# Spectral token features, sixteen-head attention, and a top-two expert layer

A Trainium2 kernel in raw Bass, and a series of changes to it. Each change is traced through the code, then its result is given.

The kernel runs three stages, `features`, `attention` and `experts`, each with its own buffers and with one instruction stream per engine. `features` turns token frames into spectral magnitudes; `attention` walks eight sequences with a prologue, a first body, a `Fori` over the middle ones and a last body, and passes products through a ring of `NB` = 3 PSUM banks. `experts` builds one-hot matrices for 64 token tiles in 8 groups of `TG` = 8, sums them on the tensor engine into a slot-to-token table, gathers token rows by that table, runs eight experts two at a time in units of 256 slots, and mixes two expert outputs per token. Within a stage, only semaphores order the engines: a producer increments on completion, and a reader or the next writer of a reused buffer waits for a count. Two-slot buffers such as `tile_hot`, `tb` and `xT` are reused under such counts.

## The inputs

The reference program's inputs, by name, type and shape:

~~~text
x: int32 [8, 1024]
L0_tok_emb_table: float32 [64, 179]
L0_tok_proj_w: float32 [77, 2112]
L0_tok_proj_b: float32 [77]
L0_tok_window: float32 [64]
L0_attn_Wq: float32 [256, 256]
L0_attn_bq: float32 [256]
L0_attn_Wk: float32 [256, 256]
L0_attn_bk: float32 [256]
L0_attn_Wv: float32 [256, 256]
L0_attn_bv: float32 [256]
L0_attn_Wo: float32 [256, 256]
L0_attn_bo: float32 [256]
L0_ffn_w_router: float32 [8, 256]
L0_ffn_w_gate: float32 [512, 256]
L0_ffn_w_down: float32 [8, 256, 512]
~~~

## The kernel

This version passes the check below. Parts that the changes do not touch are left out, as marked.

~~~python
import concourse.bass as bass
from concourse import mybir
from contextlib import ExitStack
F32 = mybir.dt.float32
BF16 = mybir.dt.bfloat16
I32 = mybir.dt.int32
U32 = mybir.dt.uint32
ALU = mybir.AluOpType
ACT = mybir.ActivationFunctionType
AX = mybir.AxisListType
B, T, V, D = 8, 1024, 64, 256
P = 128
NT = T // P
NFFT, NFRAME, NFREQ = 64, 17, 33
DEMB = 179
DST = D - DEMB
BF = B * NFRAME
NH, HD, HALF = 16, 16, 8
GH, NG = 4, 4
NE, HID, CAP = 8, 512, 1280
NTOK = B * T
NTILE = NTOK // P
NSLOT = NE * CAP
SCALE = HD ** -0.5
EPS = 1e-5
STACK = 6 * HD
VW = 32
# ... lines 28 to 30 left out
HEAD_TILES = [
# ... lines 32 to 37 left out
PV_ORDER = [
# ... lines 39 to 44 left out
NSTEP = len(HEAD_TILES)
STEPS = NG * NSTEP
TILES_OF_STEP = [4, 4, 4, 4, 2]
TILES_OF_GROUP = sum(TILES_OF_STEP)
# ... lines 49 to 61 left out
MAXB = max_banks()
MAX_FROM, MAX_TILES = 3, 13
# ... lines 64 to 67 left out
POST_USES = {(2, k): [("aT", k)] for k in range(4)} | {(3, k): [("wo", k)] for k in range(4)} \
    | {(11, k): [("x2T", k)] for k in range(4)} | {(12, 0): [("logit", 0)]}
QK_ORDER = (4, 5, 0, 1, 6, 7, 2, 3)
PRE_USES = {(1, k): [("emb", k)] for k in range(4)} | {(6, k): [("xT", k)] for k in range(4)} \
    | {(7 + k // 4, k % 4): [("qk", QK_ORDER[k])] for k in range(8)} \
    | {(9, k): [("v", 2 * k), ("v", 2 * k + 1)] for k in range(2)}
ROTARY = dict(zip([(s, k) for s in range(8, 14) for k in range(TILES_OF_STEP[s % NSTEP])],
                  [2, 2, 1, 1, 3, 2, 2, 2, 2, 1, 1, 1, 1, 1, 1, 1, 1, 1, 1, 1, 1, 1]))
STORES = {(9, 1): (1, 0), (10, 0): (0, 0), (12, 0): (1, 1), (14, 0): (0, 1)}
def extra_uses(s, k, pre, post):
    return (PRE_USES.get((s, k), []) if pre else []) + (POST_USES.get((s, k), []) if post else [])
def max_range(s, k, pre):
    g, t = divmod(s, NSTEP)
    if g + 1 == NG and not pre:
        return 0, range(0)
    n = sum(TILES_OF_STEP[:t]) + k
    return g + 1, range(max_quota(n - 1) if n else 0, max_quota(n))
def max_turned(s, k, pre):
    g, t = divmod(s, NSTEP)
    return g + 1 if (t, k) == (NSTEP - 1, 1) and (g + 1 < NG or pre) else None
def turns_of(s, post):
    g, t = divmod(s, NSTEP)
    out = []
# ... lines 91 to 94 left out
    return out
def copied_in(s, post):
    return turns_of(s + 1, post)
def body_uses(pre, post):
    r = []
    for s in range(STEPS):
# ... lines 101 to 108 left out
SEGMENTS = {
# ... lines 110 to 117 left out
ACT_USES = ("emb", "xT", "qk", "aT", "x2T")
NB = 3
# ... lines 120 to 124 left out
class Ring:
    def __init__(self, segment, b=0):
# ... lines 127 to 135 left out
        else:
            self.start = tuple(b * m + (p + f - m) for p, f, m in zip(pro, first, mid))
    def filled(self, use):
        return self.start[0] + self.at[use] + 1
    def freed(self, use):
        _, a, v = counts(self.uses[:self.at[use] + 1])
        return (True, self.start[1] + a) if by_act(use) else (False, self.start[2] + v)
def build(nc, ins, out):
# ... lines 144 to 146 left out
    with top:
        def dram(name, shape, dt):
            return nc.dram_tensor(name, shape, dt, kind="Internal").ap()
# ... lines 150 to 157 left out
        for name, shape, dt in (("zcat", [P, B, DST], F32), ("logits", [P, NTILE, NE], F32),
                                ("ident", [P, P], F32), ("b16", [P, 5, P], BF16),
                                ("iota", [P, V + 2 + NE + P], F32)):
            keep[name] = top.enter_context(nc.sbuf_tensor(name, shape, dt))
# ... lines 162 to 164 left out
def wait_for(eng, sem, value):
    if not isinstance(value, int) or value > 0:
        eng.wait_ge(sem, value)
def features(nc, scratch, keep, x_frames, pw, window, c_dft, c_ident, c_mask, c_iota):
    ctx = ExitStack()
    with ctx:
        def sb(name, shape, dt=F32):
            return ctx.enter_context(nc.sbuf_tensor(name, shape, dt))
        def sem(name):
            return ctx.enter_context(nc.semaphore(name))
        PER = 7
        groups = [(a, min(PER, BF - a)) for a in range(0, BF, PER)]
        W = 2 * NFREQ
# ... lines 178 to 191 left out
        bank = [ctx.enter_context(nc.psum_tensor(f"f_bank{i}", [P, 512], F32)) for i in range(2)]
        zbank = ctx.enter_context(nc.psum_tensor("zbank", [P, 512], F32))
        tbank = [ctx.enter_context(nc.psum_tensor(f"tbank{i}", [P, 512], F32)) for i in range(2)]
# ... lines 195 to 200 left out
        with nc.Block() as block:
            @block.sync
            def _(sp):
                for dst, src in ((xf_i[:], x_frames), (keep["iota"][:], c_iota), (win[:], window),
                                 (dft[:], c_dft), (keep["ident"][:], c_ident)):
                    sp.dma_start(dst, src).then_inc(loaded, 16)
                sp.dma_start(masks[:], c_mask).then_inc(consts_in, 16)
                sp.dma_start(pw_sb[:], pw).then_inc(consts_in, 16)
                sp.wait_ge(zero_set, 1)
                sp.dma_start(scratch["yslot"][NSLOT:NSLOT + P, :], zero[:]).then_inc(zero_out, 16)
                sp.wait_ge(zero_out, 16)
                sp.wait_ge(consts_in, 32)
            @block.vector
            def _(dve):
                nc.vector.memset(zero[:], 0.0).then_inc(zero_set, 1)
                dve.wait_ge(loaded, 80)
                nc.vector.tensor_copy(xf[:], xf_i[:]).then_inc(ids_float, 1)
                nc.vector.tensor_scalar(dftw[:], dft[:], win[:, 0:1], None, ALU.mult).then_inc(window_on, 1)
                dve.wait_ge(ids_float, 1)
                for n in range(len(groups) + 1):
                    if n < len(groups):
                        a, k = groups[n]
                        if n >= 2:
                            dve.wait_ge(spectrum_done, n - 1)
                        nc.vector.tensor_tensor(
                            onehot[:, n % 2, 0:k, :],
                            xf[:, a:a + k].unsqueeze(2).to_broadcast([NFFT, k, V]),
                            iota[0:NFFT].unsqueeze(1).to_broadcast([NFFT, k, V]),
                            ALU.is_equal).then_inc(onehot_made, 1)
                    if n >= 1:
                        a, k = groups[n - 1]
                        dve.wait_ge(squared, n)
                        nc.vector.tensor_tensor(power[:, a:a + k, :], square[:, (n - 1) % 2, 0:k, 0:NFREQ],
                                                square[:, (n - 1) % 2, 0:k, NFREQ:W], ALU.add).then_inc(powered, 1)
                dve.wait_ge(consts_in, 32)
                nc.vector.tensor_copy(keep["b16"][:], masks[:]).then_inc(masks_kept, 1)
                dve.wait_ge(z_done, 1)
                nc.vector.tensor_copy(zT[:], zbank[0:DST, 0:BF]).then_inc(z_copied, 1)
                for b in range(B):
                    dve.wait_ge(z_turned, b + 1)
                    nc.vector.tensor_copy(keep["zcat"][V:V + NFRAME, b, :],
                                          tbank[b % 2][0:NFRAME, 0:DST]).then_inc(z_kept, 1)
            @block.scalar
            def _(act):
                for n, (a, k) in enumerate(groups):
                    act.wait_ge(spectrum_done, n + 1)
                    if n >= 2:
                        act.wait_ge(powered, n - 1)
                    nc.scalar.activation(square[:, n % 2, 0:k, :],
                                         bank[n % 2][0:V, 0:k * W].rearrange("p (k w) -> p k w", w=W),
                                         ACT.Square).then_inc(squared, 1)
                act.wait_ge(powered, len(groups))
                nc.scalar.activation(mag[:], power[:], ACT.Sqrt).then_inc(mag_done, 1)
            @block.tensor
            def _(pe):
                pe.wait_ge(window_on, 1)
                for n, (a, k) in enumerate(groups):
                    pe.wait_ge(onehot_made, n + 1)
                    if n >= 2:
                        pe.wait_ge(squared, n - 1)
                    for i in range(k):
                        mm = nc.tensor.matmul(bank[n % 2][0:V, i * W:(i + 1) * W], onehot[:, n % 2, i, :],
                                              dftw[:], start=True, stop=True)
                    mm.then_inc(spectrum_done, 1)
                pe.wait_ge(mag_done, 1)
                pe.wait_ge(consts_in, 32)
                for f in range(NFREQ):
                    mm = nc.tensor.matmul(zbank[0:DST, 0:BF], pw_sb[:, f, :], mag[:, :, f],
                                          start=(f == 0), stop=(f == NFREQ - 1))
                mm.then_inc(z_done, 1)
                pe.wait_ge(z_copied, 1)
                for b in range(B):
                    if b >= 2:
                        pe.wait_ge(z_kept, b - 1)
                    nc.tensor.transpose(tbank[b % 2][0:NFRAME, 0:DST], zT[:, b * NFRAME:(b + 1) * NFRAME],
                                        keep["ident"][0:DST, 0:DST]).then_inc(z_turned, 1)
def attention(nc, scratch, keep, x_tok, emb, pb, wq, bq, wk, bk, wv, bv, wo, bo, wr, c_interp, c_rope):
    ctx = ExitStack()
    with ctx:
        def sb(name, shape, dt=F32):
            return ctx.enter_context(nc.sbuf_tensor(name, shape, dt))
        def sem(name):
            return ctx.enter_context(nc.semaphore(name))
        def psum(name, shape):
            return ctx.enter_context(nc.psum_tensor(name, shape, F32))
        ident = keep["ident"]
        identb, mask_q, mask_k = keep["b16"][:, 0, :], keep["b16"][:, 1, :], keep["b16"][:, 2, :]
        KE = V + NFRAME + 1
# ... lines 289 to 321 left out
        sums = sb("sums", [P, 2, 512])
        rec = sb("rec", [P, 4, GH, 1])
        attn = sb("attn", [P, NT, D])
        ring = [psum(f"ring{i}", [P, 512]) for i in range(NB)]
        st = [psum(f"st{i}", [P, T]) for i in range(2)]
        pv = psum("pv", [P, 512])
        weights_in, ids_in, set_once, e_ready = sem("weights_in"), sem("ids_in"), sem("set_once"), sem("e_ready")
        ring_filled, ring_freed_act, ring_freed_dve = sem("ring_filled"), sem("ring_freed_act"), sem("ring_freed_dve")
        stats_done, aggr_done, rstd_done, normed = ([sem(f"{n}{i}") for i in range(2)] for n in
                                                    ("stats_done", "aggr_done", "rstd_done", "normed"))
        h_out, hp_in, hp_biased, h2_out, xn2_out = sem("h_out"), sem("hp_in"), sem("hp_biased"), sem("h2_out"), sem("xn2_out")
        rot_dve, rot_pool = sem("rot_dve"), sem("rot_pool")
        parts_out = [sem("q_parts_out"), sem("k_parts_out")]
# ... lines 335 to 337 left out
        max_joined, m_hi, m_diff, m_parts, m_rows = (
            sem("max_joined"), sem("m_hi"), sem("m_diff"), sem("m_parts"), sem("m_rows"))
        rec_done, vals_in = sem("rec_done"), sem("vals_in")
        ROT = 10
        LOADS = 6
        NTILES = NG * TILES_OF_GROUP
        N_W = 13
        block = ctx.enter_context(nc.Block())
        def wait_freed(eng, rg, use):
            act_reads, n = rg.freed(use)
            wait_for(eng, ring_freed_act if act_reads else ring_freed_dve, n)
        def take(pe, rg, use):
            n = rg.at[use]
            if n >= NB:
# ... lines 352 to 355 left out
            return ring[n % NB]
        def filled(eng, rg, use):
            eng.wait_ge(ring_filled, rg.filled(use))
            return ring[rg.at[use] % NB]
        def rotary(eng, ops, rg, b, i, c, buf, rot_sem, start, n):
# ... lines 361 to 392 left out
        DVE_ROT = [(0, 0), (1, 1), (0, 1)]
        def dve_rotary(dve, rg, b, turn, n):
            i, c = DVE_ROT[turn]
            rotary(dve, nc.vector, rg, b, i, c, 0, rot_dve, ROT * (3 * b + turn), n)
        def store_parts(eng, b, i, c):
            if (i, c) == (1, 0):
                eng.wait_ge(rot_pool, ROT * (b + 1))
            else:
                eng.wait_ge(rot_dve, ROT * (3 * b + DVE_ROT.index((i, c)) + 1))
            eng.nop(nofuse=True)
            dst = scratch["parts"][bass.ds(b, 1), i, :, :, :, c * 512:(c + 1) * 512]
# ... lines 404 to 406 left out
        def _(sp):
# ... lines 408 to 413 left out
            for dst, src in w_rows:
                sp.dma_start(dst, src).then_inc(weights_in, 16)
            def rows_of(name, b):
                return scratch[name][bass.ds(b * T, T), :].rearrange("(t p) d -> p t d", p=P)
            def load_ids(rg, b):
                wait_for(sp, ring_filled, rg.start[0])
                sp.nop(nofuse=True)
                sp.dma_start(ids, x_tok[bass.ds(b, 1), :].to_broadcast([V, T])).then_inc(ids_in, 16)
            def store_h(rg, b):
                wait_freed(sp, rg, ("emb", 3))
# ... lines 424 to 497 left out
        def _(pool):
            pool.wait_ge(weights_in, 16 * N_W)
            def copy_values(rg, b, g):
                if rg:
                    wait_freed(pool, rg, ("v", 3))
                wait_for(pool, pv_done, (b - 1) * STEPS + (g + 1) * NSTEP)
                pool.nop(nofuse=True)
                nc.gpsimd.tensor_copy(vals[:, :, g * GH:(g + 1) * GH, 0:HD],
                                      vnext[:, :, g * GH:(g + 1) * GH, :]).then_inc(vals_in, 1)
            def turn_k(rg, b):
                for n in range(ROT):
                    rotary(pool, nc.gpsimd, rg, b, 1, 0, 1, rot_pool, ROT * b, n)
            def add_bias(b):
                pool.wait_ge(hp_in, 16 * (b + 1))
                nc.gpsimd.tensor_tensor(hp[:], hp[:], bo_sb[:].unsqueeze(1).to_broadcast([P, NT, D]),
                                        ALU.add).then_inc(hp_biased, 1)
            def body(b, rg, pre, post):
                if post:
                    copy_values(None, b, 3)
                    add_bias(b - 1)
                if pre:
                    turn_k(rg, b + 1)
                    for g in range(3):
                        copy_values(rg, b + 1, g)
            pool.wait_ge(set_once, 4)
            turn_k(Ring("pro"), 0)
            for g in range(NG):
                copy_values(Ring("pro"), 0, g)
            body(0, Ring("first"), True, False)
            with pool.Fori(1, B - 1) as b:
                body(b, Ring("mid", b), True, True)
            body(B - 1, Ring("last", B - 1), False, True)
            add_bias(B - 1)
        @block.scalar
        def _(act):
            def evac(rg, use, b):
                name, k = use
                src = filled(act, rg, use)[:]
                if name == "emb":
                    if k == 0:
                        wait_for(act, h_out, 16 * b)
                        wait_for(act, stats_done[0], NT * b)
                        wait_for(act, normed[0], NT * b)
                    nc.scalar.activation(h[:, 2 * k:2 * k + 2, :].rearrange("p t d -> p (t d)"), src,
                                         ACT.Copy).then_inc(ring_freed_act, 1)
                elif name == "qk":
                    i, c, half = k // 4, k // 2 % 2, k % 2
                    nc.scalar.activation(qk[:, i, half, c * 512:(c + 1) * 512], src, ACT.Identity,
                                         bias=qk_bias[:, i, half:half + 1]).then_inc(ring_freed_act, 1)
                else:
                    nc.scalar.activation(xnT[:, :, 256 * k:256 * (k + 1)], src.rearrange("p (c t) -> p c t", c=2),
                                         ACT.Copy).then_inc(ring_freed_act, 1)
            def exps(b, s, k, done):
                t = s % NSTEP
                act.wait_ge(st_done, b * NTILES + done + 1)
                if k == 0:
                    wait_for(act, pv_done, b * STEPS + s - 1)
                dst = probs[:, s % 2, k, :] if t < NSTEP - 1 else probs[:, s % 2, 2 * k:2 * k + 2, 0:512]
                src = st[done % 2][:] if t < NSTEP - 1 else st[done % 2][:].rearrange("p (h q) -> p h q", h=2)
                nc.scalar.activation(dst, src, ACT.Exp, scale=SCALE).then_inc(exp_done, 1)
            def copy_sums(b, g, half):
                if g < 0:
                    b, g = b - 1, NG - 1
                if half == 0:
                    act.wait_ge(pv_half, b * NG + g + 1)
                else:
                    act.wait_ge(pv_done, b * STEPS + (g + 1) * NSTEP)
                wait_for(act, rec_done, 2 * NG * b + 2 * g + half - 1)
                nc.scalar.activation(sums[:, half, :], pv[:], ACT.Copy).then_inc(pv_freed, 1)
            def body(b, rg, pre, post):
                done = 0
                for s in range(STEPS):
                    for k in range(TILES_OF_STEP[s % NSTEP]):
# ... lines 571 to 577 left out
                        for use in extra_uses(s, k, pre, post):
                            if by_act(use):
                                evac(rg, use, b + 1 if (s, k) in PRE_USES else b - 1)
            act.wait_ge(weights_in, 16 * N_W)
            rg = Ring("pro")
            for name in ("emb", "xT"):
# ... lines 584 to 597 left out
        def _(dve):
            nc.vector.memset(e_rhs[:], 0.0).then_inc(set_once, 1)
            nc.vector.memset(ks[STACK:STACK + 32, :, :, :], -1.0).then_inc(set_once, 1)
            nc.vector.memset(vals[:], 0.0).then_inc(set_once, 1)
            dve.wait_ge(set_once, 3)
            nc.vector.memset(vals[:, :, :, HD:HD + 1], 1.0).then_inc(set_once, 1)
            dve.wait_ge(weights_in, 16 * N_W)
            def norm_stats(rg, b, f, tiles):
                for t in tiles:
                    wait_freed(dve, rg, (("emb", "wo")[f], t // 2))
                    nc.vector.bn_stats(stats[:, f, t, :], (h, hp)[f][:, t, :]).then_inc(stats_done[f], 1)
            def deviation(b, f):
                dve.wait_ge(stats_done[f], NT * (b + 1))
# ... lines 611 to 616 left out
                def step(ins):
                    ins.then_inc(rstd_done[f], 1)
# ... lines 619 to 626 left out
                for r in range(3):
# ... lines 628 to 633 left out
                    y = rstd[:, f, r % 2]
            def normalise(rg, b, f, tiles):
                if tiles[0] == 0:
                    wait_for(dve, xn2_out, 16 * (b - 2 if f == 0 else b))
                    wait_for(dve, ring_filled, rg.filled(("xT", 3)) if f and ("xT", 3) in rg.at else rg.start[0])
                    dve.nop(nofuse=True)
                for t in tiles:
                    nc.vector.tensor_scalar(xn[:, t, :], (h, hp)[f][:, t, :], mv[:, f, t, 0:1], rstd[:, f, 0, t:t + 1],
                                            ALU.subtract, ALU.mult).then_inc(normed[f], 1)
            def embedding_operands(b):
                dve.wait_ge(ids_in, 16 * (b + 1))
                nc.vector.tensor_scalar(e_lhs[0:V, :], ids, iota_p[0:V], None, ALU.is_equal).then_inc(e_ready, 1)
                nc.vector.tensor_copy(e_rhs[V:V + NFRAME, DEMB:D],
                                      keep["zcat"][V:V + NFRAME, bass.ds(b, 1), :].rearrange("p b d -> p (b d)")
# ... lines 648 to 667 left out
            def scale_half(rg, b, g, half):
# ... lines 669 to 676 left out
                nc.vector.tensor_tensor(dst.rearrange("p t (h v) -> p t h v", h=GH), src[:, :, :, 0:HD],
                                        rec[:].to_broadcast([P, 4, GH, HD]), ALU.mult).then_inc(ring_freed_dve, 1)
            def read(rg, use, b):
                name, k = use
                bank = filled(dve, rg, use)
                if name == "v":
                    if k == 0:
                        wait_for(dve, vals_in, NG * b)
                    nc.vector.tensor_tensor(vnext[:, 2 * k:2 * k + 2], bank[:].rearrange("p (t h v) -> p t h v", t=2, h=NH),
                                            bv_sb[:].rearrange("p (h v) -> p h v", h=NH).unsqueeze(1)
                                            .to_broadcast([P, 2, NH, HD]), ALU.add).then_inc(ring_freed_dve, 1)
                elif name == "wo":
                    if k == 0:
# ... lines 690 to 695 left out
            def between(rg, b, s, k, pre, post):
# ... lines 697 to 703 left out
                    if s == 5:
                        normalise(rg, b + 1, 0, (2 * k, 2 * k + 1))
                    n = sum(ROTARY[t] for t in ROTARY if t < (s, k))
                    for m in range(n, n + ROTARY.get((s, k), 0)):
                        dve_rotary(dve, rg, b + 1, m // ROT, m % ROT)
                if post:
                    if s == 7:
                        norm_stats(rg, b - 1, 1, (2 * k, 2 * k + 1))
                    if (s, k) == (9, 1):
                        deviation(b - 1, 1)
                    if s == 10:
                        normalise(rg, b - 1, 1, (2 * k, 2 * k + 1))
            def body(b, rg, pre, post):
                for s in range(STEPS):
                    for k in range(TILES_OF_STEP[s % NSTEP]):
# ... lines 719 to 728 left out
                        scale_half(rg, b, g, half)
            rg = Ring("pro")
            embedding_operands(0)
            norm_stats(rg, 0, 0, range(NT))
            deviation(0, 0)
            normalise(rg, 0, 0, range(NT))
            for n in range(2 * ROT):
                dve_rotary(dve, rg, 0, n // ROT, n % ROT)
            for k in range(4):
                read(rg, ("v", k), 0)
            for n in range(2 * ROT, 3 * ROT):
                dve_rotary(dve, rg, 0, n // ROT, n % ROT)
            for m in range(len(MAXB)):
                maxima(rg, NG, m)
            shift(rg, -1, NG)
            body(0, Ring("first"), True, False)
            with dve.Fori(1, B - 1) as b:
# ... lines 746 to 751 left out
            norm_stats(rg, B - 1, 1, range(NT))
            deviation(B - 1, 1)
            normalise(rg, B - 1, 1, range(NT))
            read(rg, ("logit", 0), B - 1)
        @block.tensor
        def _(pe):
            pe.wait_ge(weights_in, 16 * N_W)
            pe.wait_ge(set_once, 4)
            def turn_rows(bank, k, src):
                for c in range(2):
                    for u in range(2):
                        mm = nc.tensor.transpose(bank[:, (2 * c + u) * P:(2 * c + u + 1) * P],
                                                 src[:, 2 * k + u, c * P:(c + 1) * P], ident[:])
                return mm
            def rows_product(bank, k, w_sb):
# ... lines 767 to 771 left out
                return mm
            def extra(rg, use, b):
                name, k = use
                bank = take(pe, rg, use)
                if name == "emb":
                    if k == 0:
                        pe.wait_ge(e_ready, 2 * (b + 1))
                    for u in range(2):
                        t = 2 * k + u
                        mm = nc.tensor.matmul(bank[:, u * D:(u + 1) * D], e_lhs[:, t * P:(t + 1) * P], e_rhs[:],
                                              start=True, stop=True)
                elif name in ("xT", "x2T"):
                    pe.wait_ge(normed[0 if name == "xT" else 1], NT * b + 2 * k + 2)
                    mm = turn_rows(bank, k, xn)
                elif name == "aT":
                    if k == 0:
                        wait_freed(pe, rg, ("turn", -1, 1))
                    mm = turn_rows(bank, k, attn)
                elif name == "qk":
                    i, c, half = k // 4, k // 2 % 2, k % 2
                    if k == QK_ORDER[0]:
                        wait_freed(pe, rg, ("xT", 3))
                    for ch in range(2):
                        mm = nc.tensor.matmul(bank[:], (wq_sb, wk_sb)[i][:, ch, half * P:(half + 1) * P],
                                              xnT[:, ch, c * 512:(c + 1) * 512], start=(ch == 0), stop=(ch == 1))
                elif name == "v":
                    mm = rows_product(bank, k, wv_sb)
                elif name == "wo":
                    wait_freed(pe, rg, ("aT", k))
                    mm = rows_product(bank, k, wo_sb)
                else:
                    wait_freed(pe, rg, ("x2T", 3))
                    for t in range(NT):
                        for c in range(2):
                            mm = nc.tensor.matmul(bank[:, t * NE:(t + 1) * NE], xnT[:, c, t * P:(t + 1) * P],
                                                  wr_sb[:, c, :], start=(c == 0), stop=(c == 1))
                mm.then_inc(ring_filled, 1)
# ... lines 809 to 875 left out
            def body(b, rg, pre, post):
                done = 0
                for s in range(STEPS):
                    tiles = TILES_OF_STEP[s % NSTEP]
                    for k in range(tiles):
                        score_tile(b, s, k, done)
                        done += 1
                        g, ms = max_range(s, k, pre)
                        for m in ms[:2]:
                            max_bank(rg, b, g, m)
                        if max_turned(s, k, pre) is not None:
                            max_turn(rg, b, max_turned(s, k, pre))
                        if s >= 1 or post:
                            at = (b, s - 1) if s else (b - 1, STEPS - 1)
                            if k == 1:
                                sum_step(*at, 0)
                            if k == (2 if tiles > 2 else 1):
                                sum_step(*at, 1)
                        for m in ms[2:]:
                            max_bank(rg, b, g, m)
                        for use in extra_uses(s, k, pre, post):
                            extra(rg, use, b + 1 if (s, k) in PRE_USES else b - 1)
                    for g, half in turns_of(s, post):
                        turn_half(rg, b, g, half)
            rg = Ring("pro")
            for name in ("emb", "xT"):
                for k in range(4):
                    extra(rg, (name, k), 0)
            for k in QK_ORDER:
                extra(rg, ("qk", k), 0)
            for k in range(4):
                extra(rg, ("v", k), 0)
            for m in range(len(MAXB)):
                max_bank(rg, -1, NG, m)
            max_turn(rg, -1, NG)
# ... lines 911 to 921 left out
def experts(nc, scratch, keep, wg, wd, out):
    ctx = ExitStack()
    with ctx:
        def sb(name, shape, dt=F32):
            return ctx.enter_context(nc.sbuf_tensor(name, shape, dt))
        def sem(name):
            return ctx.enter_context(nc.semaphore(name))
        def psum(name):
            return ctx.enter_context(nc.psum_tensor(name, [P, 512], F32))
        N = NTILE
# ... lines 932 to 938 left out
        selb = sb("selb", [P, N, NE], BF16)
        spare = keep["iota"][:, V + 1:V + 2]
        ecap = keep["iota"][:, V + 2:V + 2 + NE]
        NC = NSLOT // P
        TG = 8
        slot_hl = sb("slot_hl", [P, 2, N, 2], I32)
        slot_hlf = sb("slot_hlf", [P, 2, N, 2])
        place_hot = sb("place_hot", [P, 2, TG, 2, P], BF16)
        tile_hot = sb("tile_hot", [P, 2, TG, 2, 3, NC], BF16)
        token_f = sb("token_f", [P, 2, NC])
        token = sb("token", [P, NC], I32)
        c_rows = keep["iota"][:, V + 2 + NE:V + 2 + NE + P]
        NX = 8
        idx = sb("idx", [P, NX, 2], I32)
        NXS = 5
# ... lines 954 to 956 left out
        UN = 2
        NU = CAP // (UN * P)
# ... lines 959 to 966 left out
        wcol = sb("wcol", [P, NX, 2])
        tb = [psum(f"tb{i}") for i in range(2)]
        hbk = [psum(f"hbk{i}") for i in range(4)]
        yb_ = [psum(f"ybk{i}") for i in range(2)]
        w_in, tri_done, route_step = sem("w_in"), sem("tri_done"), sem("route_step")
        exp_out = sem("exp_out")
        hot_made, hot_used = sem("hot_made"), sem("hot_used")
        idx_set = sem("idx_set")
        wd_in = [sem(f"wd_in{i}") for i in range(2)]
        xs_in = [sem(f"xs_in{i}") for i in range(NXS)]
        x_turned, xT_made, hid_done, h_made = sem("x_turned"), sem("xT_made"), sem("hid_done"), sem("h_made")
        y_done, y_copied = sem("y_done"), sem("y_copied")
        y_out = [sem(f"y_out{i}") for i in range(2)]
# ... lines 980 to 988 left out
        def store_y(sp, pair, m):
            n = pair * (2 * NU) + m
            wait_for(sp, y_copied, n + 1)
            sp.dma_start(scratch["yslot"][bass.ds(n * UN * P, UN * P), :].rearrange("(t p) d -> p t d", p=P),
                         ys[:, m % 2, :].rearrange("p (t d) -> p t d", t=UN)).then_inc(y_out[m % 2], 16)
        @block.vector
        def _(dve):
            def step(ins):
                count[0] += 1
                ins.then_inc(route_step, 1)
                dve.wait_ge(route_step, count[0])
# ... lines 1000 to 1070 left out
            for gr in range(N // TG):
                ts = slice(gr * TG, (gr + 1) * TG)
                if gr >= 2:
                    dve.wait_ge(hot_used, gr - 1)
                v.tensor_tensor(place_hot[:, gr % 2], slot_hlf[:, 1, ts, :].unsqueeze(3).to_broadcast([P, TG, 2, P]),
                                c_rows.unsqueeze(1).unsqueeze(1).to_broadcast([P, TG, 2, P]),
                                ALU.is_equal).then_inc(hot_made, 1)
                hot = tile_hot[:, gr % 2]
                step(v.tensor_tensor(hot[:, :, :, 0, :], slot_hlf[:, 0, ts, :].unsqueeze(3).to_broadcast([P, TG, 2, NC]),
                                     c_rows[:, 0:NC].unsqueeze(1).unsqueeze(1).to_broadcast([P, TG, 2, NC]),
                                     ALU.is_equal))
                v.tensor_scalar(hot[:, :, :, 1, :], hot[:, :, :, 0, :], keep["iota"][:, V:V + 1], None,
                                ALU.mult).then_inc(hot_made, 1)
                v.tensor_tensor(hot[:, :, :, 2, :], hot[:, :, :, 0, :],
                                c_rows[:, ts].unsqueeze(2).unsqueeze(3).to_broadcast([P, TG, 2, NC]),
                                ALU.mult).then_inc(hot_made, 1)
            dve.wait_ge(hot_used, N // TG)
            sums = hbk[0][:, 0:2 * NC].rearrange("p (k c) -> p k c", k=2)
            step(v.tensor_scalar(token_f[:, 1, :], sums[:, 1, :], float(P), None, ALU.mult))
            step(v.tensor_tensor(token_f[:, 0, :], sums[:, 0, :], token_f[:, 1, :], ALU.add))
            step(v.tensor_copy(token[:], token_f[:, 0, :]))
            marks["tokens"] = count[0]
            def copy_out(pair, m):
                n = pair * (2 * NU) + m
                dve.wait_ge(y_done, n + 1)
                wait_for(dve, y_out[m % 2], 16 * (pair * NU + m // 2))
                v.tensor_copy(ys[:, m % 2, :], yb_[m % 2][:]).then_inc(y_copied, 1)
            def expert_pair(pair):
                for m in range(2 * NU):
                    n = pair * (2 * NU) + m
                    wait_for(dve, x_turned, n + 1)
                    if m >= 2:
                        wait_for(dve, hid_done, 2 * n - 2)
                    v.tensor_copy(xT[:, m % 2].rearrange("p c t -> p (c t)"), tb[m % 2][:]).then_inc(xT_made, 1)
                    if m >= 2:
                        copy_out(pair, m - 2)
                copy_out(pair, 2 * NU - 2)
                copy_out(pair, 2 * NU - 1)
# ... lines 1109 to 1111 left out
            def tile_group(q):
                for i in range(NX):
# ... lines 1114 to 1120 left out
                    v.scalar_tensor_tensor(hh[:, i, :], ya[:, i, :], wcol[:, i, 0:1], hh[:, i, :],
                                           ALU.mult, ALU.add).then_inc(half_mixed, 1)
                    dve.wait_ge(half_mixed, n + 1)
                    v.scalar_tensor_tensor(oo[:, i, :], yb[:, i, :], wcol[:, i, 1:2], hh[:, i, :],
                                           ALU.mult, ALU.add).then_inc(mixed, 1)
            tile_group(0)
            with dve.Fori(1, N // NX) as q:
                tile_group(q)
        @block.scalar
        def _(act):
            act.wait_ge(route_step, marks["logits"])
            nc.scalar.activation(route["e"][:], route["l"][:], ACT.Exp).then_inc(exp_out, 1)
            def expert_pair(pair):
                for m in range(2 * NU):
                    n = pair * (2 * NU) + m
                    for f in range(2):
                        act.wait_ge(hid_done, 2 * n + f + 1)
                        if m >= 2:
                            act.wait_ge(y_done, n - 1)
                        nc.scalar.activation(hT[:, m % 2, 2 * f:2 * f + 2, :].rearrange("p f t -> p (f t)"),
                                             hbk[2 * (m % 2) + f][:], ACT.Silu).then_inc(h_made, 1)
            expert_pair(0)
            with act.Fori(1, NE // 2) as pair:
                expert_pair(pair)
            def tile_group(q):
                for i in range(NX):
                    n = q * NX + i
                    act.wait_ge(mixed, n + 1)
                    act.nop(nofuse=True)
                    act.dma_start(out[bass.ds(n * P, P), :], oo[:, i, :]).then_inc(o_out[i], 16)
            tile_group(0)
            with act.Fori(1, N // NX) as q:
                tile_group(q)
        @block.tensor
        def _(pe):
            pe.wait_ge(route_step, marks["chosen"])
            for k in range(2):
                nc.tensor.matmul(tb[k][:], keep["b16"][:, 3 + k, :], selb[:].rearrange("p t e -> p (t e)"),
                                 start=True, stop=True).then_inc(tri_done, 1)
            pe.wait_ge(w_in, 16)
            for gr in range(N // TG):
                pe.wait_ge(hot_made, 3 * (gr + 1))
                for t in range(TG):
                    for k in range(2):
                        mm = nc.tensor.matmul(hbk[0][:, 0:2 * NC], place_hot[:, gr % 2, t, k, :],
                                              tile_hot[:, gr % 2, t, k, 1:3, :].rearrange("p a c -> p (a c)"),
                                              start=(gr == 0 and t == 0 and k == 0),
                                              stop=(gr == N // TG - 1 and t == TG - 1 and k == 1))
                mm.then_inc(hot_used, 1)
            pe.wait_ge(route_step, marks["tokens"])
            def out_rows(pair, m):
                n = pair * (2 * NU) + m
                wait_for(pe, h_made, 2 * n + 2)
                if m % NU == 0:
                    pe.wait_ge(wd_in[m // NU], 16 * (pair + 1))
                wait_for(pe, y_copied, n - 1) if m >= 2 else wait_for(pe, y_copied, pair * (2 * NU))
                for t in range(UN):
                    for f in range(4):
                        mm = nc.tensor.matmul(yb_[m % 2][:, t * D:(t + 1) * D], hT[:, m % 2, f, t * P:(t + 1) * P],
                                              wd_sb[:, m // NU, f, :], start=(f == 0), stop=(f == 3))
                mm.then_inc(y_done, 1)
            def expert_pair(pair):
                for m in range(2 * NU):
                    n = pair * (2 * NU) + m
                    pe.wait_ge(xs_in[m % NXS], 32 * (pair * 2 + m // NXS + 1))
                    wait_for(pe, xT_made, n - 1) if m >= 2 else wait_for(pe, xT_made, pair * (2 * NU))
                    for c in range(2):
                        for t in range(UN):
                            mm = nc.tensor.transpose(tb[m % 2][:, (c * UN + t) * P:(c * UN + t + 1) * P],
                                                     xs[:, m % NXS, t, c * P:(c + 1) * P], keep["ident"][:])
                    mm.then_inc(x_turned, 1)
                    pe.wait_ge(xT_made, n + 1)
                    wait_for(pe, h_made, 2 * n - 2) if m >= 2 else wait_for(pe, h_made, pair * (4 * NU))
                    for f in range(4):
                        for c in range(2):
                            mm = nc.tensor.matmul(hbk[2 * (m % 2) + f // 2][:, (f % 2) * 256:(f % 2) * 256 + 256],
                                                  wg_sb[:, c, f * P:(f + 1) * P], xT[:, m % 2, c, :],
                                                  start=(c == 0), stop=(c == 1))
                        if f % 2:
                            mm.then_inc(hid_done, 1)
                    if m >= 1:
                        out_rows(pair, m - 1)
                out_rows(pair, 2 * NU - 1)
            expert_pair(0)
            with pe.Fori(1, NE // 2) as pair:
                expert_pair(pair)
        @block.sync
        def _(sp):
            sp.dma_start(wg_sb[:], wg).then_inc(w_in, 16)
            def expert_pair(pair):
                for m in range(2 * NU):
                    n = pair * (2 * NU) + m
                    if m % NU == 0:
                        e = m // NU
                        wait_for(sp, y_done, pair * (2 * NU))
                        sp.dma_start(wd_sb[:, e], wd[bass.ds(pair * 2 + e, 1)].rearrange("o p f d -> (o p) f d")
                                     ).then_inc(wd_in[e], 16)
                    if m >= 3:
                        store_y(sp, pair, m - 3)
                for m in range(2 * NU - 3, 2 * NU):
                    store_y(sp, pair, m)
            expert_pair(0)
            with sp.Fori(1, NE // 2) as pair:
                expert_pair(pair)
            for i in range(2):
                sp.wait_ge(y_out[i], 16 * (n_units // 2))
            def tile_group(q):
                for i in range(NX):
                    n = q * NX + i
                    wait_for(sp, mixed, n - NX + 1)
                    sp.nop(nofuse=True)
                    sp.dma_start(hh[:, i, :], scratch["h2"][bass.ds(n * P, P), :]).then_inc(hh_in[i], 16)
            tile_group(0)
            with sp.Fori(1, N // NX) as q:
                tile_group(q)
            for i in range(NX):
                sp.wait_ge(o_out[i], 16 * (N // NX))
        @block.gpsimd
        def _(pool):
            pool.wait_ge(route_step, marks["tokens"])
            def expert_pair(pair):
                for m in range(2 * NU):
                    n = pair * (2 * NU) + m
                    wait_for(pool, x_turned, n - NXS + 1) if m >= NXS else wait_for(pool, x_turned, pair * (2 * NU))
                    pool.nop(nofuse=True)
                    nc.gpsimd.tensor_copy(xidx[:, m % NXS, :], token[:, bass.ds(n * UN, UN)]).then_inc(idx_set, 1)
                    pool.wait_ge(idx_set, n + 1)
                    pool.nop(nofuse=True)
                    for t in range(UN):
                        nc.gpsimd.indirect_dma_start(
                            xs[:, m % NXS, t, :], None, scratch["xn2"],
                            bass.IndirectOffsetOnAxis(xidx[:, m % NXS, t:t + 1].bitcast(U32), 0)
                            ).then_inc(xs_in[m % NXS], 16)
            expert_pair(0)
            with pool.Fori(1, NE // 2) as pair:
                expert_pair(pair)
            for i in range(2):
                pool.wait_ge(y_out[i], 16 * (n_units // 2))
            def tile_group(q):
                for i in range(NX):
                    n = q * NX + i
                    wait_for(pool, ya_in[i], 32 * q)
                    pool.nop(nofuse=True)
                    nc.gpsimd.tensor_copy(idx[:, i, :], slot[:, bass.ds(n, 1), :].rearrange("p t k -> p (t k)")
                                          ).then_inc(gidx_set, 1)
                for i in range(NX):
                    n = q * NX + i
                    pool.wait_ge(gidx_set, n + 1)
                    wait_for(pool, mixed, n - NX + 1)
                    pool.nop(nofuse=True)
                    for k, dst in enumerate((ya, yb)):
# ... lines 1272 to 1304 left out
def kernel(**inputs):
# ... lines 1306 to 1328 left out
    ins = [nc.dram_tensor(k, a.shape, mybir.dt.from_np(a.dtype), kind="ExternalInput").ap() for k, a in arrays.items()]
    out = nc.dram_tensor("out", (NTOK, D), F32, kind="ExternalOutput").ap()
# ... lines 1331 to 1334 left out
~~~

## The check

Each version is built for the chip and then run in the instruction-level simulator with its race detector on. The run must end, and the outputs must be finite and agree with the reference within bounds. A version can fail by a data race (a PSUM bank conflict among them), a semaphore race, a deadlock, NaN or inf, wrong values, a read of memory that it has not written, or a refusal by the build. The simulator fills memory that was never written with NaN and refuses most reads of bytes that still belong to an earlier tile.

## Change 1, to the kernel above

This one passes the check and is taken as given; some later changes start from it.

~~~diff
--- before.py
+++ after.py
@@ -970,7 +970,8 @@
         yb_ = [psum(f"ybk{i}") for i in range(2)]
         w_in, tri_done, route_step = sem("w_in"), sem("tri_done"), sem("route_step")
         exp_out = sem("exp_out")
-        hot_made, hot_used = sem("hot_made"), sem("hot_used")
+        tile_made, hot_made, hot_used = sem("tile_made"), sem("hot_made"), sem("hot_used")
+        rows_made, tiles_made = sem("rows_made"), sem("tiles_made")
         idx_set = sem("idx_set")
         wd_in = [sem(f"wd_in{i}") for i in range(2)]
         xs_in = [sem(f"xs_in{i}") for i in range(NXS)]
~~~

## Change 2, on top of change 1

~~~diff
--- before.py
+++ after.py
@@ -901,6 +901,7 @@
             for name in ("emb", "xT"):
                 for k in range(4):
                     extra(rg, (name, k), 0)
+            pe.wait_ge(weights_in, 16 * N_W)
             for k in QK_ORDER:
                 extra(rg, ("qk", k), 0)
             for k in range(4):
@@ -942,7 +943,8 @@
         NC = NSLOT // P
         TG = 8
         slot_hl = sb("slot_hl", [P, 2, N, 2], I32)
-        slot_hlf = sb("slot_hlf", [P, 2, N, 2])
+        slot_hlf = sb("slot_hlf", [P, 2, N, 2], BF16)
+        rows_b = sb("rows_b", [P, P], BF16)
         place_hot = sb("place_hot", [P, 2, TG, 2, P], BF16)
         tile_hot = sb("tile_hot", [P, 2, TG, 2, 3, NC], BF16)
         token_f = sb("token_f", [P, 2, NC])
~~~

The change adds a tensor-engine wait on `weights_in` before the prologue's "qk" products, stores `slot_hlf` as BF16, and allocates a BF16 buffer `rows_b`. Two things are to be checked: whether every value in `slot_hlf` is exact in BF16, so that `is_equal` against the F32 `c_rows` selects the same entries, and whether `weights_in` reaches `16 * N_W` without work queued behind the added wait.

`slot_hlf` has the shape of the I32 buffer `slot_hl` and, by its name, holds those integers as floats. The printed lines compare it twice: `slot_hlf[:, 1, ts, :]` with the 128 columns of `c_rows`, and `slot_hlf[:, 0, ts, :]` with `c_rows[:, 0:NC]`, where `NC` is 10240 / 128 = 80. `c_rows`, a slice of the `iota` constants, is taken as the row numbers 0 to 127, so a match needs a whole number below 128. BF16 has 8 significant bits, so whole numbers up to 256 are exact, and a larger one rounds to 256 or above, outside `c_rows`. The Trainium skill, page "VectorE: DVE Perf Modes", gives FP32 internal compute, so `is_equal` selects the same entries.

The storage fits too. `slot_hlf` has 256 elements per partition and shrinks from 1024 to 512 bytes; `rows_b` takes 256, and the diff gives it no instruction.

The tensor engine's stream opens with `pe.wait_ge(weights_in, 16 * N_W)`, that is 16 * 13 = 208, ahead of the first "emb" product. The added wait asks the same engine for the same 208 on the same semaphore. By then the count has been reached, so no work queued behind the added wait is needed to supply it.

Verdict: it passes the check.

Result: the version passed the check.

## Change 3, to the kernel above

~~~diff
--- before.py
+++ after.py
@@ -72,8 +72,8 @@
     | {(7 + k // 4, k % 4): [("qk", QK_ORDER[k])] for k in range(8)} \
     | {(9, k): [("v", 2 * k), ("v", 2 * k + 1)] for k in range(2)}
 ROTARY = dict(zip([(s, k) for s in range(8, 14) for k in range(TILES_OF_STEP[s % NSTEP])],
-                  [2, 2, 1, 1, 3, 2, 2, 2, 2, 1, 1, 1, 1, 1, 1, 1, 1, 1, 1, 1, 1, 1]))
-STORES = {(9, 1): (1, 0), (10, 0): (0, 0), (12, 0): (1, 1), (14, 0): (0, 1)}
+                  [1, 1, 1, 1, 1, 2, 1, 1, 1, 0, 1, 1, 1, 1, 1, 1, 1, 1, 1, 1, 0, 0]))
+STORES = {(10, 1): (1, 0), (11, 0): (0, 0), (13, 0): (0, 1), (14, 0): (1, 1)}
 def extra_uses(s, k, pre, post):
     return (PRE_USES.get((s, k), []) if pre else []) + (POST_USES.get((s, k), []) if post else [])
 def max_range(s, k, pre):
@@ -325,6 +325,7 @@
         ring = [psum(f"ring{i}", [P, 512]) for i in range(NB)]
         st = [psum(f"st{i}", [P, T]) for i in range(2)]
         pv = psum("pv", [P, 512])
+        emb_in, values_set = sem("emb_in"), sem("values_set")
         weights_in, ids_in, set_once, e_ready = sem("weights_in"), sem("ids_in"), sem("set_once"), sem("e_ready")
         ring_filled, ring_freed_act, ring_freed_dve = sem("ring_filled"), sem("ring_freed_act"), sem("ring_freed_dve")
         stats_done, aggr_done, rstd_done, normed = ([sem(f"{n}{i}") for i in range(2)] for n in
@@ -341,7 +342,7 @@
         ROT = 10
         LOADS = 6
         NTILES = NG * TILES_OF_GROUP
-        N_W = 13
+        N_W = 10
         block = ctx.enter_context(nc.Block())
         def wait_freed(eng, rg, use):
             act_reads, n = rg.freed(use)
~~~

The change rewrites the `ROTARY` and `STORES` schedules, creates the semaphores `emb_in` and `values_set`, and lowers `N_W` from 13 to 10. Two things are to be checked: whether `weights_in` at `16 * N_W` means that every weight load has landed before its first reader, and whether `ROTARY` issues all the `dve_rotary` steps whose `rot_dve` counts `store_parts` awaits.

SP issues the weights in one loop, `for dst, src in w_rows:`, each with `.then_inc(weights_in, 16)` and no wait between them. The old waits asked for 16 * 13 = 208, which takes thirteen loads, and the diff leaves `w_rows` alone. The tensor, vector, gpsimd and scalar engines now ask for 160.

The Trainium skill, page "DMA: Bandwidth & Descriptors", states that a load's 16 is counted by engines that finish independently, and that a partial total does not tell which bytes have landed. With 208 on the way, 160 can come from the first ten loads, or from a set in which later loads count while an earlier one is unfinished. `act.wait_ge(weights_in, 16 * N_W)` may pass after either, with a weight buffer still unwritten.

`ROTARY` now sums to 20, while the three `DVE_ROT` turns of `ROT` = 10 need 30. For sequence 1, `store_parts` of (0, 1) asks `rot_dve` for 60 against 30 + 20 = 50. That fault lies in the body; the `weights_in` waits stand before the prologue and are met first.

Verdict: it fails with a semaphore race.

Result: the version failed with a semaphore race.

~~~text
SemaphoreRace: Activation (I-1013) waits for semaphore $118 weights_in >= 160, which can be met by SP (I-476) (incremented it to 16), SP (I-477) (incremented it to 32), SP (I-478) (incremented it to 48), SP (I-479) (incremented it to 64), SP (I-480) (incremented it to 80), SP (I-481) (incremented it to 96), SP (I-482) (incremented it to 112), SP (I-483) (incremented it to 128), SP (I-484) (incremented it to 144), SP (I-485) (incremented it to 160) and also by SP (I-479) (incremented it to 64), SP (I-480) (incremented it to 80), SP (I-481) (incremented it to 96), SP (I-482) (incremented it to 112), SP (I-483) (incremented it to 128), SP (I-484) (incremented it to 144), SP (I-485) (incremented it to 160), SP (I-486) (incremented it to 176), SP (I-487) (incremented it to 192), SP (I-488) (incremented it to 208): on hardware the wait may pass after either.
~~~

## Change 4, on top of change 1

~~~diff
--- before.py
+++ after.py
@@ -1077,14 +1077,9 @@
                                 c_rows.unsqueeze(1).unsqueeze(1).to_broadcast([P, TG, 2, P]),
                                 ALU.is_equal).then_inc(hot_made, 1)
                 hot = tile_hot[:, gr % 2]
-                step(v.tensor_tensor(hot[:, :, :, 0, :], slot_hlf[:, 0, ts, :].unsqueeze(3).to_broadcast([P, TG, 2, NC]),
-                                     c_rows[:, 0:NC].unsqueeze(1).unsqueeze(1).to_broadcast([P, TG, 2, NC]),
-                                     ALU.is_equal))
-                v.tensor_scalar(hot[:, :, :, 1, :], hot[:, :, :, 0, :], keep["iota"][:, V:V + 1], None,
-                                ALU.mult).then_inc(hot_made, 1)
-                v.tensor_tensor(hot[:, :, :, 2, :], hot[:, :, :, 0, :],
-                                c_rows[:, ts].unsqueeze(2).unsqueeze(3).to_broadcast([P, TG, 2, NC]),
-                                ALU.mult).then_inc(hot_made, 1)
+                v.tensor_tensor(hot[:, :, :, 0, :], slot_hlf[:, 0, ts, :].unsqueeze(3).to_broadcast([P, TG, 2, NC]),
+                                c_rows[:, 0:NC].unsqueeze(1).unsqueeze(1).to_broadcast([P, TG, 2, NC]),
+                                ALU.is_equal).then_inc(tile_made, 1)
             dve.wait_ge(hot_used, N // TG)
             sums = hbk[0][:, 0:2 * NC].rearrange("p (k c) -> p k c", k=2)
             step(v.tensor_scalar(token_f[:, 1, :], sums[:, 1, :], float(P), None, ALU.mult))
@@ -1131,6 +1126,11 @@
         def _(act):
             act.wait_ge(route_step, marks["logits"])
             nc.scalar.activation(route["e"][:], route["l"][:], ACT.Exp).then_inc(exp_out, 1)
+            for gr in range(N // TG):
+                hot = tile_hot[:, gr % 2]
+                act.wait_ge(tile_made, gr + 1)
+                nc.scalar.activation(hot[:, :, :, 1, :], hot[:, :, :, 0, :], ACT.Copy,
+                                     scale=keep["iota"][:, V:V + 1]).then_inc(rows_made, 1)
             def expert_pair(pair):
                 for m in range(2 * NU):
                     n = pair * (2 * NU) + m
@@ -1160,7 +1160,9 @@
                                  start=True, stop=True).then_inc(tri_done, 1)
             pe.wait_ge(w_in, 16)
             for gr in range(N // TG):
-                pe.wait_ge(hot_made, 3 * (gr + 1))
+                pe.wait_ge(hot_made, gr + 1)
+                pe.wait_ge(rows_made, gr + 1)
+                pe.wait_ge(tiles_made, gr + 1)
                 for t in range(TG):
                     for k in range(2):
                         mm = nc.tensor.matmul(hbk[0][:, 0:2 * NC], place_hot[:, gr % 2, t, k, :],
@@ -1180,16 +1182,21 @@
                         mm = nc.tensor.matmul(yb_[m % 2][:, t * D:(t + 1) * D], hT[:, m % 2, f, t * P:(t + 1) * P],
                                               wd_sb[:, m // NU, f, :], start=(f == 0), stop=(f == 3))
                 mm.then_inc(y_done, 1)
+            def turn_unit(pair, m):
+                n = pair * (2 * NU) + m
+                pe.wait_ge(xs_in[m % NXS], 32 * (pair * 2 + m // NXS + 1))
+                wait_for(pe, xT_made, n - 1 if m >= 2 else pair * (2 * NU))
+                for c in range(2):
+                    for t in range(UN):
+                        mm = nc.tensor.transpose(tb[m % 2][:, (c * UN + t) * P:(c * UN + t + 1) * P],
+                                                 xs[:, m % NXS, t, c * P:(c + 1) * P], keep["ident"][:])
+                mm.then_inc(x_turned, 1)
             def expert_pair(pair):
+                turn_unit(pair, 0)
                 for m in range(2 * NU):
                     n = pair * (2 * NU) + m
-                    pe.wait_ge(xs_in[m % NXS], 32 * (pair * 2 + m // NXS + 1))
-                    wait_for(pe, xT_made, n - 1) if m >= 2 else wait_for(pe, xT_made, pair * (2 * NU))
-                    for c in range(2):
-                        for t in range(UN):
-                            mm = nc.tensor.transpose(tb[m % 2][:, (c * UN + t) * P:(c * UN + t + 1) * P],
-                                                     xs[:, m % NXS, t, c * P:(c + 1) * P], keep["ident"][:])
-                    mm.then_inc(x_turned, 1)
+                    if m + 1 < 2 * NU:
+                        turn_unit(pair, m + 1)
                     pe.wait_ge(xT_made, n + 1)
                     wait_for(pe, h_made, 2 * n - 2) if m >= 2 else wait_for(pe, h_made, pair * (4 * NU))
                     for f in range(4):
@@ -1238,6 +1245,12 @@
                 sp.wait_ge(o_out[i], 16 * (N // NX))
         @block.gpsimd
         def _(pool):
+            for gr in range(N // TG):
+                hot = tile_hot[:, gr % 2]
+                pool.wait_ge(tile_made, gr + 1)
+                nc.gpsimd.tensor_tensor(hot[:, :, :, 2, :], hot[:, :, :, 0, :],
+                                        c_rows[:, gr * TG:(gr + 1) * TG].unsqueeze(2).unsqueeze(3)
+                                        .to_broadcast([P, TG, 2, NC]), ALU.mult).then_inc(tiles_made, 1)
             pool.wait_ge(route_step, marks["tokens"])
             def expert_pair(pair):
                 for m in range(2 * NU):
~~~

The change moves the two products in `tile_hot` to the scalar and gpsimd engines under new semaphores, and makes the tensor engine transpose one unit ahead through `turn_unit`. Two things are to be checked: whether each `tile_hot` half is rewritten only after its scalar, gpsimd and tensor readers finish, and whether `turn_unit` overwrites `tb[m % 2]` only after its copy to `xT`, without a circular wait.

Per group the vector engine raises `hot_made` once after `place_hot` and `tile_made` once after block 0. The scalar and gpsimd engines wait for `tile_made` at `gr + 1`, read block 0 and write the disjoint blocks 1 and 2. The tensor engine waits for `hot_made`, `rows_made` and `tiles_made`, each from one engine, then raises `hot_used` on the group's last matmul; the Trainium skill, page "TensorE: Matmul & The Clock Gate", has matmuls complete in program order. At `gr >= 2` the vector engine waits for `hot_used` at `gr - 1`, which covers all readers of group `gr - 2`. The dependence runs from a group to the group two later, so it has no circle.

A pair has `2 * NU` = 10 units. `turn_unit` for unit n waits for `xT_made` at `n - 1`, the copy of unit n - 2 out of the same `tb` bank, or at `pair * (2 * NU)` for m below 2. Turning unit n + 1 early needs the copy of unit n - 1, which asks `hid_done` for 2n - 4, through unit n - 3, already issued. Its gather asks `x_turned` for n - 3, also issued. Each wait points backwards.

Verdict: it passes the check.

Result: the version passed the check.

## Change 5, on top of change 2

~~~diff
--- before.py
+++ after.py
@@ -72,8 +72,8 @@
     | {(7 + k // 4, k % 4): [("qk", QK_ORDER[k])] for k in range(8)} \
     | {(9, k): [("v", 2 * k), ("v", 2 * k + 1)] for k in range(2)}
 ROTARY = dict(zip([(s, k) for s in range(8, 14) for k in range(TILES_OF_STEP[s % NSTEP])],
-                  [2, 2, 1, 1, 3, 2, 2, 2, 2, 1, 1, 1, 1, 1, 1, 1, 1, 1, 1, 1, 1, 1]))
-STORES = {(9, 1): (1, 0), (10, 0): (0, 0), (12, 0): (1, 1), (14, 0): (0, 1)}
+                  [1, 1, 1, 1, 1, 2, 1, 1, 1, 0, 1, 1, 1, 1, 1, 1, 1, 1, 1, 1, 0, 0]))
+STORES = {(10, 1): (1, 0), (11, 0): (0, 0), (13, 0): (0, 1), (14, 0): (1, 1)}
 def extra_uses(s, k, pre, post):
     return (PRE_USES.get((s, k), []) if pre else []) + (POST_USES.get((s, k), []) if post else [])
 def max_range(s, k, pre):
@@ -325,6 +325,7 @@
         ring = [psum(f"ring{i}", [P, 512]) for i in range(NB)]
         st = [psum(f"st{i}", [P, T]) for i in range(2)]
         pv = psum("pv", [P, 512])
+        emb_in = sem("emb_in")
         weights_in, ids_in, set_once, e_ready = sem("weights_in"), sem("ids_in"), sem("set_once"), sem("e_ready")
         ring_filled, ring_freed_act, ring_freed_dve = sem("ring_filled"), sem("ring_freed_act"), sem("ring_freed_dve")
         stats_done, aggr_done, rstd_done, normed = ([sem(f"{n}{i}") for i in range(2)] for n in
@@ -601,7 +602,6 @@
             nc.vector.memset(vals[:], 0.0).then_inc(set_once, 1)
             dve.wait_ge(set_once, 3)
             nc.vector.memset(vals[:, :, :, HD:HD + 1], 1.0).then_inc(set_once, 1)
-            dve.wait_ge(weights_in, 16 * N_W)
             def norm_stats(rg, b, f, tiles):
                 for t in tiles:
                     wait_freed(dve, rg, (("emb", "wo")[f], t // 2))
@@ -707,9 +707,9 @@
                     for m in range(n, n + ROTARY.get((s, k), 0)):
                         dve_rotary(dve, rg, b + 1, m // ROT, m % ROT)
                 if post:
-                    if s == 7:
-                        norm_stats(rg, b - 1, 1, (2 * k, 2 * k + 1))
-                    if (s, k) == (9, 1):
+                    if s == 4:
+                        norm_stats(rg, b - 1, 1, range(4 * k, 4 * k + 4))
+                    if (s, k) == (5, 1):
                         deviation(b - 1, 1)
                     if s == 10:
                         normalise(rg, b - 1, 1, (2 * k, 2 * k + 1))
@@ -732,11 +732,12 @@
             norm_stats(rg, 0, 0, range(NT))
             deviation(0, 0)
             normalise(rg, 0, 0, range(NT))
-            for n in range(2 * ROT):
-                dve_rotary(dve, rg, 0, n // ROT, n % ROT)
+            dve.wait_ge(weights_in, 16 * N_W)
+            for n in range(ROT):
+                dve_rotary(dve, rg, 0, 0, n)
             for k in range(4):
                 read(rg, ("v", k), 0)
-            for n in range(2 * ROT, 3 * ROT):
+            for n in range(ROT, 3 * ROT):
                 dve_rotary(dve, rg, 0, n // ROT, n % ROT)
             for m in range(len(MAXB)):
                 maxima(rg, NG, m)
@@ -755,7 +756,7 @@
             read(rg, ("logit", 0), B - 1)
         @block.tensor
         def _(pe):
-            pe.wait_ge(weights_in, 16 * N_W)
+            pe.wait_ge(emb_in, 48)
             pe.wait_ge(set_once, 4)
             def turn_rows(bank, k, src):
                 for c in range(2):
@@ -885,6 +886,10 @@
                             max_bank(rg, b, g, m)
                         if max_turned(s, k, pre) is not None:
                             max_turn(rg, b, max_turned(s, k, pre))
+                        extras = [(use, b + 1 if (s, k) in PRE_USES else b - 1) for use in extra_uses(s, k, pre, post)]
+                        if tiles == 2:
+                            for use, seq in extras:
+                                extra(rg, use, seq)
                         if s >= 1 or post:
                             at = (b, s - 1) if s else (b - 1, STEPS - 1)
                             if k == 1:
@@ -893,8 +898,9 @@
                                 sum_step(*at, 1)
                         for m in ms[2:]:
                             max_bank(rg, b, g, m)
-                        for use in extra_uses(s, k, pre, post):
-                            extra(rg, use, b + 1 if (s, k) in PRE_USES else b - 1)
+                        if tiles > 2:
+                            for use, seq in extras:
+                                extra(rg, use, seq)
                     for g, half in turns_of(s, post):
                         turn_half(rg, b, g, half)
             rg = Ring("pro")
~~~

The change respreads `ROTARY` and `STORES`, moves second-norm statistics earlier, shifts `weights_in` waits, reorders extra products in two-tile steps, and makes the tensor engine start on `emb_in`. Two things are to be checked: whether `emb_in` reaches 48 once the operands the tensor engine first needs have landed, and whether `ROTARY` issues every `dve_rotary` step that `store_parts` counts on `rot_dve`.

The diff creates `emb_in` in `attention`, so all its uses are in the diff. There is one: `pe.wait_ge(emb_in, 48)` at the head of the tensor engine's stream. No load receives an increment of it; the loop over `w_rows` still raises `weights_in`. The count stays at 0, and 48 is never met.

Every tensor product of the stage sits behind that wait, including the `mm.then_inc(ring_filled, 1)` in `extra`, so `ring_filled` stays at 0. The scalar engine's `evac` of ("emb", 0) goes through `filled`, waits for `ring_filled`, and never raises `ring_freed_act`. The vector engine's `norm_stats(rg, 0, 0, range(NT))` waits in `wait_freed` for `ring_freed_act`. All three engines stand still, and no instruction of any engine can raise `emb_in`.

`ROTARY` now sums to 20, while the three `DVE_ROT` turns of `ROT` = 10 need 30: for sequence 1, `store_parts` of (0, 1) asks `rot_dve` for 60 against 30 + 20 = 50. That shortage belongs to the body and is not reached, because the prologue's first product never starts.

Verdict: it deadlocks.

Result: the version deadlocked.

~~~text
DeadlockException: Deadlock detected!
simulate(): machine quiescent with 25 timeline(s) still parked — deadlock:
  core 0 I-1014: parked on SemWait { wait: SyncWait { sync_type: semaphore, id: 121, ant_name: Some("ring_filled"), wait_mode: sem_ge_imm, wait_value: Some(1), wait_reg: None }, receive_overhead_ns: 8 }
  core 0 I-1016: parked on DeviceAcquire { device: Engine { engine: Activation, component: WAIT_STAGE }, role: OTHER, parts: DeviceParts { mask: 65535, mode: 0 } }
  core 0 I-1018: parked on DeviceAcquire { device: Engine { engine: Activation, component: WAIT_STAGE }, role: OTHER, parts: DeviceParts { mask: 65535, mode: 0 } }
  core 0 I-1020: parked on DeviceAcquire { device: Engine { engine: Activation, component: WAIT_STAGE }, role: OTHER, parts: DeviceParts { mask: 65535, mode: 0 } }
[cut]
~~~
